# A change to a kernel

A Trainium2 kernel in raw Bass. Each change is traced through the code before it is run; then its result is given, and at the end why.

## The inputs

From the reference program:

~~~python
kernel_name = 'mk_flamingo_gated_d1_seqx_r2_4460f4'
~~~

The reference program's inputs, by name, type and shape:

~~~text
x: float32 [4, 1024, 512]
ctx_1024: float32 [4, 1024, 512]
g_xattn: float32 [1]
g_ffn: float32 [1]
L0_ffn_w_gate: float32 [1536, 512]
L0_ffn_w_up: float32 [1536, 512]
L0_ffn_w_down: float32 [512, 1536]
~~~

## The kernel

This version passes the check below. Parts that the changes do not touch are left out, as marked.

~~~python
from contextlib import ExitStack
import concourse.bass as bass
import numpy as np
from concourse import mybir
ALU = mybir.AluOpType
ACT = mybir.ActivationFunctionType
AX = mybir.AxisListType
F32 = mybir.dt.float32
F32R = mybir.dt.float32r
F16 = mybir.dt.float16
I16 = mybir.dt.int16
U16 = mybir.dt.uint16
RMAX = bass.bass_isa.ReduceOp.max
B, T, H, NH, HD, I = 4, 1024, 512, 16, 32, 1536
N = B * T
NT = N // 128
OT = I // 128
CC = H // 128
NCH = N // 512
MAGIC = 12582912.0
QMAX = 32767.0
SCALE = float(np.float32(1.0) / np.sqrt(np.float32(HD)))
NU = B * NH // 2
NPAIR = NU // 2
LEAD = 4
class Program:
    def __init__(self, nc, ctx):
        self.nc, self.ctx = nc, ctx
        self.q = {e: [] for e in ("pe", "act", "dve", "pool", "sp")}
        self.sems, self.count = {}, {}
        self.seen = {e: {} for e in self.q}
    def sem(self, name):
        if name not in self.sems:
            self.sems[name] = self.ctx.enter_context(self.nc.semaphore(name))
            self.count[name] = 0
        return self.sems[name]
    def wait(self, eng, waits):
        for t in waits:
            if t is None:
                continue
            name, value = t
            if self.seen[eng].get(name, 0) >= value:
                continue
            self.seen[eng][name] = value
            s = self.sems[name]
            self.q[eng].append(lambda e, s=s, value=value: e.wait_ge(s, value))
    def op(self, eng, fn, waits, sig=True):
        self.wait(eng, waits)
        if not sig:
            self.q[eng].append(fn)
            return None
        name = "s_" + eng
        s = self.sem(name)
        self.count[name] += 1
        self.q[eng].append(lambda e: fn(e).then_inc(s, 1))
        return (name, self.count[name])
    def dma(self, key, out, in_, *waits, eng="sp"):
        self.wait(eng, waits)
        s = self.sem("d_" + key)
        self.count["d_" + key] += 16
        self.q[eng].append(lambda e: e.dma_start(out, in_).then_inc(s, 16))
        return ("d_" + key, self.count["d_" + key])
    def barrier(self):
        now = [(n, v) for n, v in self.count.items()]
        for e in self.q:
            self.wait(e, now)
    def mm(self, o, l, r, start, stop, *w, sig=False, skip=False):
        return self.op("pe", lambda e: e.matmul(o, l, r, start=start, stop=stop, skip_group_check=skip), w, sig)
    def tr(self, o, i, ident, *w, sig=False):
        return self.op("pe", lambda e: e.transpose(o, i, ident), w, sig)
    def act(self, o, i, f, *w, scale=1.0, bias=0.0):
        return self.op("act", lambda e: e.activation(o, i, f, bias=bias, scale=scale), w)
    def tt(self, eng, o, a, b, op, *w, sig=True):
        return self.op(eng, lambda e: e.tensor_tensor(o, a, b, op), w, sig)
    def ts(self, eng, o, a, s1, s2, op0, op1, *w, sig=True):
        if op1 is None:
            return self.op(eng, lambda e: e.tensor_scalar(o, a, s1, None, op0), w, sig)
        return self.op(eng, lambda e: e.tensor_scalar(o, a, s1, s2, op0, op1), w, sig)
    def stt(self, o, a, s, b, op0, op1, *w):
        return self.op("dve", lambda e: e.scalar_tensor_tensor(o, a, s, b, op0, op1), w)
    def maxabs(self, o, i, *w):
        return self.op("dve", lambda e: e.tensor_reduce(o, i, AX.X, ALU.max, apply_absolute_value=True), w)
    def rowmax(self, o, i, *w):
        return self.op("dve", lambda e: e.tensor_reduce(o, i, AX.X, ALU.max), w)
    def rowmin(self, o, i, *w):
        return self.op("dve", lambda e: e.tensor_reduce(o, i, AX.X, ALU.min), w)
    def product_max(self, o, a, b, acc, *w):
        return self.op("dve", lambda e: e.tensor_tensor_reduce(out=o, in0=a, in1=b, scale=1.0, scalar=0.0, op0=ALU.mult,
                                                               op1=ALU.max, accum_out=acc), w)
    def recip(self, o, i, *w):
        return self.op("dve", lambda e: e.reciprocal(o, i), w)
    def copy(self, eng, o, i, *w):
        return self.op(eng, lambda e: e.tensor_copy(o, i), w)
    def fill(self, eng, o, v, *w):
        return self.op(eng, lambda e: e.memset(o, v), w)
class Arena:
    def __init__(self, nc):
        self.nc, self.at, self.end = nc, (nc.sbuf_base + 63) // 64 * 64, nc.sbuf_usable_end // 64 * 64
    def __call__(self, name, shape, dt):
        size = int(np.prod(shape[1:])) * {F32: 4, F32R: 4, F16: 2, I16: 2, U16: 2}[dt]
        t = self.nc.alloc_sbuf_tensor_at(name, shape, dt, offset=self.at)
        self.at += (size + 63) // 64 * 64
        assert self.at <= self.end, (name, self.at, self.end)
        return t
def flamingo_block_kernel(nc, x, ctx_in, gx, gf, wg, wu, wd, cos_d, sin_d, id_d, bias_d, out):
    with ExitStack() as ctx:
        P = Program(nc, ctx)
        A = Arena(nc)
# ... lines 109 to 111 left out
        def _(e):
            for f in P.q["sp"]:
                f(e)
        @block.tensor
        def _(e):
            for f in P.q["pe"]:
                f(e)
        @block.vector
        def _(e):
            for f in P.q["dve"]:
                f(e)
        @block.scalar
        def _(e):
            for f in P.q["act"]:
                f(e)
        @block.gpsimd
        def _(e):
            for f in P.q["pool"]:
                f(e)
def build(nc, ctx, P, A, x, ctx_in, gx, gf, wg, wu, wd, cos_d, sin_d, id_d, bias_d, out):
    x2_d = nc.dram_tensor("x2_scratch", (N, H), F32).ap()
    gate_d = nc.dram_tensor("gate_scratch", (OT, 128, N), F32).ap()
    up_d = nc.dram_tensor("up_scratch", (OT, 128, N), F32).ap()
    wt_d = [[nc.dram_tensor(f"wt{m}{j}_scratch", (128, OT, H), F16).ap() for j in range(2)] for m in range(3)]
# ... lines 136 to 138 left out
    out_rows = out.rearrange("b t c -> (b t) c")
    x2r = x2_d.rearrange("(b i p) c -> b p i c", b=B, p=128)
    quad = [ctx.enter_context(nc.psum_tensor(f"quad{i}", [128, 1024], F32)) for i in range(4)]
    slotb = quad[0:2]
    score = [quad[2][:, 0:512], quad[2][:, 512:1024]]
    odb = [quad[3][:, 0:512], quad[3][:, 512:1024]]
    ident = A("ident", [128, 128], F32)
    gg = A("gg", [128, 2], F32)
    tg = A("tg", [128, 2], F32)
    half = A("half", [128, 8], F32)
    mv1 = A("mv1", [128, NT, 2], F32)
# ... lines 150 to 158 left out
    mxg = A("mxg", [128, 48], F32)
    start_of_phase = A.at
    t_id = P.dma("id", ident[:, :], id_d)
    P.dma("g", gg[:, 0:1], gx.rearrange("(a n) -> a n", a=1).to_broadcast([128, 1]))
    t_g = P.dma("g", gg[:, 1:2], gf.rearrange("(a n) -> a n", a=1).to_broadcast([128, 1]))
    t_tg = P.act(tg[:, :], gg[:, :], ACT.Tanh, t_g)
    t_half = P.fill("pool", half[:, :], -0.5)
    NXL, NWL, NWQ, NP = 4, 4, 3, 3
    cos = A("cos", [128, 8, HD], F32)
    sin = A("sin", [128, 8, HD], F32)
    biasf = A("biasf", [32, T], F32)
    biasr = A("biasr", [32, T], F32R)
    ones = A("ones", [128, HD], F32)
    xg = [A(f"xg{i}", [128, 8, 128], F32) for i in range(4)]
    cg = [A(f"cg{i}", [128, 8, 128], F32) for i in range(4)]
    xn = A("xn", [128, 8, 128], F32)
    t1 = [A(f"t1{i}", [128, 8, 128], F32) for i in range(2)]
    t2 = A("t2", [128, 8, 128], F32)
    hi = [A(f"hi{i}", [128, T], F32R) for i in range(2)]
    lo = [A(f"lo{i}", [128, T], F32R) for i in range(2)]
    QA = [A(f"QA{i}", [128, 2 * T], F32R) for i in range(4)]
    KA = [A(f"KA{i}", [128, 2 * T], F32R) for i in range(4)]
    Pb = [A(f"P{i}", [128, 2, 512], F32) for i in range(NP)]
    odT = [A(f"odT{i}", [128, T], F32) for i in range(2)]
    rdn = [A(f"rdn{i}", [128, 8, 2], F32) for i in range(2)]
    x2s = [A(f"x2s{i}", [128, 8, 128], F32) for i in range(2)]
    cm = [A(f"cm{i}", [128, 16], F32) for i in range(2)]
    crow = [A(f"crow{i}", [16, 128], F32R) for i in range(2)]
    st1 = [A(f"st1{i}", [128, 6], F32) for i in range(2)]
    st2 = A("st2", [128, 8, 4, 6], F32)
    rmx = A("rmx", [128, 8, 4], F32)
    rmn = A("rmn", [128, 8, 4], F32)
    ya = [A(f"ya{i}", [128, 8], F32) for i in range(4)]
    xl = [A(f"xl{i}", [128, H], F32) for i in range(NXL)]
    wsc = A("wsc", [128, 12 * 16], F32)
    wrc = A("wrc", [128, 12 * 16], F32)
    wl = [A(f"wl{i}", [128, 512], F32) for i in range(NWL)]
    wq = [A(f"wq{i}", [128, 512], F32) for i in range(NWQ)]
    wh = [[A(f"wh{i}{j}", [128, 512], F16) for j in range(2)] for i in range(2)]
    end_of_attention = A.at
    P.dma("cs", cos[:, :, :], cos_d)
    t_cs = P.dma("cs", sin[:, :, :], sin_d)
    t_bf = P.dma("bias", biasf[:, :], bias_d)
    t_ones = P.fill("pool", ones[:, :], 1.0)
    slot_free = [None, None]
    slot_at = [0]
    def slot():
        k = slot_at[0] % 2
        slot_at[0] += 1
        return k, slotb[k]
# ... lines 209 to 212 left out
        t0 = P.tt("pool", nwt[1][:, :], nwt[0][:, :], half[:, :], ALU.pow, t, t_half)
# ... lines 214 to 219 left out
    xl_free = [None] * NXL
    st_free = [None, None]
    t_rs1 = [None] * B
    t_xl = {}
    def ln1_steps(first, last):
        a, z = 8 * first, 8 * last
        for n in range(a, z + 2):
            if n < z:
                k = n % NXL
                t_xl[n] = P.dma(f"xl{k}", xl[k][:, :], x_rows[128 * n:128 * n + 128, :], xl_free[k])
            if n >= a + 2:
                m = n - 2
                t = P.op("dve", lambda e, m=m: e.bn_stats(st1[m % 2][:, :], xl[m % NXL][:, :]), [t_xl[m], st_free[m % 2]])
                xl_free[m % NXL] = t
                st_free[m % 2] = P.op("dve", lambda e, m=m: e.bn_aggr(mv1[:, m, :], st1[m % 2][:, :]), [t])
                if m % 8 == 7:
                    t_rs1[m // 8] = rstd(mv1, rs1, m // 8, st_free[m % 2])
            yield
    wl_free = [None] * NWL
    wq_free = [None] * NWQ
    wh_free = [[None] * 2, [None] * 2]
    sc_free = [None]
    t_w = [[None] * 4 for _ in range(3)]
    n_w = [0]
    def w_tile(m, k):
        if m < 2:
            return (wg, wu)[m][128 * k:128 * k + 128, :]
        return wd[128 * (k // 3):128 * (k // 3) + 128, 512 * (k % 3):512 * (k % 3) + 512]
    def weight_steps(m):
        loaded, scaled = {}, {}
        def load(k):
            j = n_w[0] % NWL
            n_w[0] += 1
            loaded[k] = (j, P.dma(f"wl{j}", wl[j][:, :], w_tile(m, k), wl_free[j]))
# ... lines 254 to 262 left out
        t_rc = P.recip(wrc[:, :], wsc[:, :], t, sc_free[0])
# ... lines 264 to 269 left out
        yield
        t = P.ts("dve", wmx[:, 4 * m + 2:4 * m + 3], wmx[:, 4 * m + 1:4 * m + 2], 1.0 / 256.0, None, ALU.mult, None, t_mx)
        t = P.recip(wmx[:, 4 * m + 3:4 * m + 4], wmx[:, 4 * m + 2:4 * m + 3], t)
        t_sc = P.ts("dve", wsc[:, :], wsc[:, :], wmx[:, 4 * m + 3:4 * m + 4], None, ALU.mult, None, t)
        for k in range(14):
            if k + 2 < 12:
                load(k + 2)
            if k < 12:
                j, t = loaded[k]
                c = k % NWQ
                blk = wl[j][:, :].rearrange("p (b e) -> p b e", e=32)
                rb = wrc[:, 16 * k:16 * k + 16].unsqueeze(2).to_broadcast([128, 16, 32])
                sb = wsc[:, 16 * k:16 * k + 16].unsqueeze(2).to_broadcast([128, 16, 32])
                t = P.tt("dve", blk, blk, rb, ALU.mult, t, t_rc)
                t = P.ts("dve", wl[j][:, :], wl[j][:, :], MAGIC, MAGIC, ALU.add, ALU.subtract, t)
                t = P.tt("pool", wq[c][:, :].rearrange("p (b e) -> p b e", e=32), blk, sb, ALU.mult, t, t_sc, wq_free[c])
                wl_free[j] = t
                scaled[k] = t
                sc_free[0] = t
            if k >= 2:
                n = k - 2
                c, h = n % NWQ, n % 2
                s, ps = slot()
                for a in range(4):
                    tp = P.tr(ps[:, 128 * a:128 * a + 128], wq[c][:, 128 * a:128 * a + 128], ident[:, :],
                              scaled[n], slot_free[s], t_id, sig=a == 3)
                wq_free[c] = tp
# ... lines 297 to 299 left out
                for i, tw in ((0, th), (1, tl)):
                    if m < 2:
                        dst, src = wt_d[m][i][:, n, :], wh[h][i][:, :]
                    else:
                        ct, pc = n // 3, n % 3
                        dst = wt_d[m][i][:, 4 * pc:4 * pc + 4, 128 * ct:128 * ct + 128]
                        src = wh[h][i][:, :].rearrange("p (a n) -> p a n", a=4)
                    wh_free[h][i] = P.dma(f"wh{h}{i}", dst, src, tw)
                t_w[m] = wh_free[0] + wh_free[1]
            yield
    t_load = [None] * NPAIR
    xg_free = [None] * 4
    cg_free = [None] * 4
    t_rope = [[None, None] for _ in range(NPAIR)]
    xn_free = [None]
    t1_free = [None, None]
    t2_free = [None]
    hi_free = [None, None]
    def load_pair(p):
        b, g, k = p // 4, p % 4, p % 4
        c = slice(128 * g, 128 * g + 128)
        tb = P.dma(f"cg{k}", cg[k][:, :, :], cr[b, :, :, c], cg_free[k])
        ta = P.dma(f"xg{k}", xg[k][:, :, :], xr[b, :, :, c], xg_free[k])
        t_load[p] = (ta, tb)
    def normalize(p):
        b, k = p // 4, p % 4
        for i in range(8):
            n = 8 * b + i
            t = P.ts("dve", xn[:, i, :], xg[k][:, i, :], mv1[:, n, 0:1], rs1[:, n:n + 1], ALU.subtract, ALU.mult,
                     t_load[p][0], t_rs1[b], xn_free[0])
        return t
    def rope(p, w, ts_):
        src = cg[p % 4] if w else xn
        v = src[:, :, :].rearrange("p i (h d) -> p i h d", d=HD)
        o1 = t1[w][:, :, :].rearrange("p i (h d) -> p i h d", d=HD)
        o2 = t2[:, :, :].rearrange("p i (h d) -> p i h d", d=HD)
        cb = cos[:, :, :].unsqueeze(2).to_broadcast([128, 8, 4, HD])
        sb = sin[:, :, :].unsqueeze(2).to_broadcast([128, 8, 4, HD])
        ta = P.tt("pool", o1, v, cb, ALU.mult, ts_, t_cs, t1_free[w])
        P.tt("pool", o2[:, :, :, 0:16], v[:, :, :, 16:32], sb[:, :, :, 0:16], ALU.mult, t2_free[0])
        tb = P.tt("pool", o2[:, :, :, 16:32], v[:, :, :, 0:16], sb[:, :, :, 16:32], ALU.mult)
        t = P.tt("pool", t1[w][:, :, :], t1[w][:, :, :], t2[:, :, :], ALU.add, ta, tb)
        t2_free[0] = t
        if w == 0:
            xn_free[0] = tb
        t_rope[p][w] = t
    t_hl = [[None, None] for _ in range(NPAIR)]
    def transposed(p, w):
        s, ps = slot()
        for i in range(8):
            tp = P.tr(ps[:, 128 * i:128 * i + 128], t1[w][:, i, :], ident[:, :], t_rope[p][w], slot_free[s], t_id, sig=i == 7)
        t1_free[w] = tp
        th = P.act(hi[w][:, :], ps[:, :], ACT.Copy, tp, hi_free[w])
        tl = P.tt("dve", lo[w][:, :], ps[:, :], hi[w][:, :], ALU.subtract, th, hi_free[w])
        slot_free[s] = tl
        t_hl[p][w] = (th, tl)
    buf_free = [None] * 4
    t_stack = [None] * NU
    def stack(p):
        (qh, ql), (kh, kl) = t_hl[p]
        for j in range(2):
            u = 2 * p + j
            k = u % 4
            h0 = 2 * (u % 8)
            for a in range(2):
                r = slice(32 * (2 * j + a), 32 * (2 * j + a) + 32)
                c = slice(a * T, a * T + T)
                for w, dst, rows in ((0, QA[k], ((hi, qh), (hi, qh), (lo, ql))), (1, KA[k], ((hi, kh), (lo, kl), (hi, kh)))):
                    for n, (src, ts_) in enumerate(rows):
                        P.dma(f"st{k}", dst[32 * n:32 * n + 32, c].bitcast(F32), src[w][r, :].bitcast(F32), ts_, buf_free[k])
            for i in range(2):
                t = P.dma(f"st{k}", KA[k][96 + i:97 + i, :].bitcast(F32).rearrange("a (h t) -> a h t", h=2),
                          biasr[16 * i + h0:16 * i + h0 + 2, :].bitcast(F32), t_bias, *t_aux[k])
            t_stack[u] = t
        for w in range(2):
            hi_free[w] = t_stack[2 * p + 1]
    cm_free = [None, None]
    crow_free = [None, None]
    t_max = [None] * NU
    t_c = [None] * NU
    def max_step(u, s):
        qt, a = s // 2, s % 2
        k = u % 4
        sl, ps = slot()
        for c in range(2):
            tp = P.mm(ps[:, 512 * c:512 * c + 512], QA[k][0:98, a * T + 128 * qt:a * T + 128 * qt + 128],
                      KA[k][0:98, a * T + 512 * c:a * T + 512 * c + 512], True, True,
                      slot_free[sl], t_stack[u], *t_aux[k], sig=c == 1)
        t = P.rowmax(cm[u % 2][:, 8 * a + qt:8 * a + qt + 1], ps[:, :], tp, cm_free[u % 2])
        slot_free[sl] = t
        t_max[u] = t
    def row_of_maxima(u):
        k = u % 2
        sl, ps = slot()
        tp = P.mm(ps[0:16, 0:128], cm[k][:, :], ident[:, :], True, True, slot_free[sl], t_max[u], t_id, sig=True)
        cm_free[k] = tp
        t = P.act(crow[k][:, :], ps[0:16, 0:128], ACT.Copy, tp, crow_free[k], scale=-1.0)
        slot_free[sl] = t
        t_c[u] = P.dma(f"crow{k}", QA[u % 4][98:99, :].bitcast(F32).rearrange("a (n q) -> a n q", q=128),
                       crow[k][:, :].bitcast(F32), t, t_max[u])
        crow_free[k] = t_c[u]
    S_free = [None, None]
    P_free = [None] * NP
    OD_free = [None, None]
    od_out = [None, None]
    n_step = [0]
    t_od = {}
    def exp_step(u, s):
        qc, kt = s // 8, s % 8
        k = u % 4
        pb = n_step[0] % NP
        n_step[0] += 1
        te = []
        for a in range(2):
            tp = P.mm(score[a], KA[k][0:99, a * T + 128 * kt:a * T + 128 * kt + 128],
                      QA[k][0:99, a * T + 512 * qc:a * T + 512 * qc + 512], True, True,
                      S_free[a], t_c[u], sig=True)
            t = P.act(Pb[pb][:, a, :], score[a], ACT.Exp, tp, P_free[pb], scale=SCALE)
            S_free[a] = t
            te.append(t)
        if s == 15:
            buf_free[k] = tp
        return (u, qc, kt, pb, te)
    def pv_step(u, qc, kt, pb, te):
        p, j = u // 2, u % 2
        z = (2 * u + qc) % 2
        od = odb[z]
        for a in range(2):
            c = 32 * (2 * j + a)
            P.mm(od[32 * a:32 * a + 32, :], cg[p % 4][:, kt, c:c + 32], Pb[pb][:, a, :], kt == 0, kt == 7,
                 OD_free[z], *te, t_load[p][1], t_ones)
        for a in range(2):
            tp = P.mm(od[64 + 32 * a:96 + 32 * a, :], ones[:, :], Pb[pb][:, a, :], kt == 0, kt == 7, sig=a == 1)
        P_free[pb] = tp
        if kt == 7:
            if qc == 1 and j == 1:
                cg_free[p % 4] = tp
            t = P.act(odT[u % 2][:, 512 * qc:512 * qc + 512], od, ACT.Copy, tp, od_out[u % 2])
            OD_free[z] = t
            t_od[(u, qc)] = t
    x2s_free = [None, None]
    rdn_free = [None, None]
    t_x2 = {}
    t_store = [None] * NPAIR
    def post(u):
        p, j = u // 2, u % 2
        b, g, k = p // 4, p % 4, p % 4
        y = x2s[p % 2][:, :, 64 * j:64 * j + 64]
        sl, ps = slot()
        for i in range(8):
            tp = P.tr(ps[:, 128 * i:128 * i + 128], odT[u % 2][:, 128 * i:128 * i + 128], ident[:, :],
                      slot_free[sl], t_od[(u, 0)], t_od[(u, 1)], sig=i == 7)
        od_out[u % 2] = tp
        v = ps[:, :].rearrange("p (i c) -> p i c", c=128)
        t = P.recip(rdn[j][:, :, :], v[:, :, 64::32], tp, rdn_free[j])
        t = P.ts("dve", rdn[j][:, :, :], rdn[j][:, :, :], tg[:, 0:1], None, ALU.mult, None, t, t_tg)
        t = P.tt("dve", y.rearrange("p i (h d) -> p i h d", d=HD), v[:, :, 0:64].rearrange("p i (h d) -> p i h d", d=HD),
                 rdn[j][:, :, :].unsqueeze(3).to_broadcast([128, 8, 2, HD]), ALU.mult, t, x2s_free[p % 2])
        slot_free[sl] = t
        rdn_free[j] = t
        t_x2[u] = P.tt("pool", y, y, xg[k][:, :, 64 * j:64 * j + 64], ALU.add, t)
        if j == 1:
            xg_free[k] = t_x2[u]
            t_store[p] = P.dma(f"x2s{p % 2}", x2r[b, :, :, 128 * g:128 * g + 128], x2s[p % 2][:, :, :], t_x2[u - 1], t_x2[u])
    st2_free = [None]
    t_st2 = [None]
    def post_stats(p, part):
        g, y = p % 4, x2s[p % 2]
        if part < 2:
            for i in range(4 * part, 4 * part + 4):
                t = P.op("dve", lambda e, i=i: e.bn_stats(st2[:, i, g, :], y[:, i, :]), [t_x2[2 * p + 1], t_x2[2 * p], st2_free[0]])
        elif part == 2:
            t = P.rowmax(rmx[:, :, g], y[:, :, :], t_x2[2 * p + 1], st2_free[0])
        else:
            t = P.rowmin(rmn[:, :, g], y[:, :, :], t_x2[2 * p + 1], st2_free[0])
            x2s_free[p % 2] = t
        t_st2[0] = t
    t_ym = [None]
    ya_free = [None]
    def ln2(b):
        s = slice(8 * b, 8 * b + 8)
        for i in range(8):
            t = P.op("dve", lambda e, i=i: e.bn_aggr(mv2[:, 8 * b + i, :], st2[:, i, :, :].rearrange("p g s -> p (g s)")), [t_st2[0]])
        ta = P.rowmax(ya[0][:, :], rmx[:, :, :], t_st2[0], ya_free[0])
        tb = P.rowmin(ya[1][:, :], rmn[:, :, :], t_st2[0])
        st2_free[0] = tb
        tr = rstd(mv2, rs2, b, t)
        t = P.tt("dve", ya[2][:, :], ya[0][:, :], mv2[:, s, 0], ALU.subtract, ta, t)
        t = P.tt("dve", ya[3][:, :], mv2[:, s, 0], ya[1][:, :], ALU.subtract, tb)
        t = P.tt("dve", ya[0][:, :], ya[2][:, :], ya[3][:, :], ALU.max, t)
        t = P.tt("dve", ymax[:, s], ya[0][:, :], rs2[:, s], ALU.mult, t, tr)
        ya_free[0] = t
        t_ym[0] = t
    def side():
        for m in range(3):
            for _ in weight_steps(m):
                yield
                yield
    load_pair(0)
    rope(0, 1, t_load[0][1])
    for _ in ln1_steps(0, 1):
        pass
    rope(0, 0, normalize(0))
    transposed(0, 1)
    transposed(0, 0)
    t_bias = P.copy("dve", biasr[:, :], biasf[:, :], t_bf)
    t_aux = []
    for i in range(4):
        t_aux.append([P.fill("dve", QA[i][96:128, :].bitcast(F32), 1.0), P.fill("dve", KA[i][96:128, :].bitcast(F32), 1.0)])
    jobs = [ln1_steps(1, B), side()]
    def side_step():
        while jobs:
            try:
                next(jobs[0])
                return
            except StopIteration:
                jobs.pop(0)
    prev = None
    for U in range(-2, NU + 2):
        for s in range(16):
            m = U * 16 + s + 16 + LEAD
            if U % 2 == 0:
                p = (U + 4) // 2
                if p < NPAIR and s == 0:
                    load_pair(p)
                if p < NPAIR and s == 4:
                    while t_rs1[p // 4] is None:
                        side_step()
                    rope(p, 1, t_load[p][1])
                    rope(p, 0, normalize(p))
                if s == 1 and (U + 2) // 2 < NPAIR:
                    stack((U + 2) // 2)
            cur = exp_step(U, s) if 0 <= U < NU else None
            if U % 2 == 1 and s in (5, 10) and (U + 3) // 2 < NPAIR:
                transposed((U + 3) // 2, 1 if s == 5 else 0)
            if m % 16 == 1 and 0 < m // 16 <= NU:
                row_of_maxima(m // 16 - 1)
            if 0 <= m // 16 < NU:
                max_step(m // 16, m % 16)
            if prev is not None:
                pv_step(*prev)
            prev = cur
            if s == 3 and 1 <= U <= NU:
                post(U - 1)
            if U % 2 == 0 and 2 <= U <= NU:
                p = U // 2 - 1
                if s in (5, 6, 7, 8):
                    post_stats(p, s - 5)
                if s == 9 and p % 4 == 3:
                    ln2(p // 4)
            if U >= 0:
                side_step()
    while jobs:
        side_step()
    gq_at = A.end - 2 * OT * N
    gq = nc.alloc_sbuf_tensor_at("gq", [128, OT, N], I16, offset=gq_at)
    Wg = [nc.alloc_sbuf_tensor_at(f"Wg{i}", [128, OT, H], F16, offset=A.end - (2 - i) * 2 * OT * H) for i in range(2)]
    A.at = start_of_phase
    x_hi = A("x_hi", [128, CC, N], F16)
    x_lo = A("x_lo", [128, CC, N], F16)
    NEV, GW = 3, 1024
    ev = [A(f"ev{i}", [128, GW], F32) for i in range(NEV)]
    after_x = A.at
    NXF = 4
# ... lines 564 to 566 left out
    def scalar():
        k = n_qs[0]
        n_qs[0] += 1
        return qs[:, k:k + 1]
    def global_max(src, *w):
        a, b = red[2 * n_red[0]], red[2 * n_red[0] + 1]
        n_red[0] += 1
        t = P.rowmax(a[:, :], src, *w)
        t = P.op("pool", lambda e: e.partition_all_reduce(b[:, :], a[:, :], 128, RMAX), [t])
        return b, t
# ... lines 577 to 591 left out
    b0, t = global_max(ymax[:, :], t_ym[0])
# ... lines 593 to 602 left out
    def load_x(n):
        k = n % NXF
        t_xf[n] = P.dma(f"xf{k}", xf[k][:, :], x2_d[128 * n:128 * n + 128, :], xf_free[k], *end)
    def quant_x(n):
        k = n % NXF
        t = P.ts("dve", xf[k][:, :], xf[k][:, :], mv2[:, n, 0:1], rs2[:, n:n + 1], ALU.subtract, ALU.mult, t_xf[n])
        t_xt[n] = P.ts("dve", xf[k][:, :], xf[k][:, :], rx, MAGIC, ALU.mult, ALU.add, t, t_sx)
# ... lines 610 to 612 left out
        ps = quad[3][:, 512 * z:512 * z + 512]
# ... lines 614 to 616 left out
        src = ps.rearrange("p (a n) -> p a n", a=4)
# ... lines 618 to 663 left out
    A.at = after_x
    NGT, NSG = 3, 2
# ... lines 666 to 677 left out
    t_f2 = P.ts("dve", f2, sg, 1.0 / 65536.0, None, ALU.mult, None, t_sg)
    def view(n):
        return gq[:, n // 4, GW * (n % 4):GW * (n % 4) + GW]
    def load_gate(n):
        k = n % NGT
        t_gt[n] = P.dma(f"gt{k}", gt[k][:, :], gate_d[n // 4, :, GW * (n % 4):GW * (n % 4) + GW],
                        gt_free[k], t_gd[(n // 4, n % 4)], gate_done)
    def sigmoid(n, *w):
        k = n % NSG
        t = P.act(sgm[k][:, :], view(n), ACT.Sigmoid, t_gq[n], sgm_free[k], t_sg, scale=sg)
        t = P.ts("dve", sgq[k][:, :], sgm[k][:, :], 65536.0, 65535.0, ALU.mult, ALU.min, t, sgq_free[k])
        sgm_free[k] = t
        return t
# ... lines 691 to 701 left out
    def gate_b(n, r2, t_r2):
        k = n % NSG
        t = sigmoid(n)
        t = P.stt(view(n), sgq[k][:, :], r2, view(n), ALU.mult, ALU.mult, t, t_r2)
        sgq_free[k] = t
        t_gq[n] = t
    Wu_free = [gate_done, gate_done]
    t_wu = [None, None]
    def load_wu(ot):
        k = ot % 2
        for i in range(2):
            t_wu[k] = P.dma(f"Wu{k}", Wu[k][i][:, 0, :], wt_d[1][i][:, ot, :], Wu_free[k], xf_free[0], xf_free[1], xf_free[2], xf_free[3])
# ... lines 714 to 738 left out
    A.at = start_of_phase
    NUF, NUQ = 4, 2
# ... lines 741 to 748 left out
    NXR = 3
# ... lines 750 to 755 left out
    n_uf = [0]
    def load_up(key, ot, sl, w):
        k = n_uf[0] % NUF
        n_uf[0] += 1
        t_uf[key] = (k, P.dma(f"uf{k}", uf[k][:, 0:w], up_d[ot, :, sl], uf_free[k], *end))
    def load_product(n):
        load_up(n, n // 4, slice(GW * (n % 4), GW * (n % 4) + GW), GW)
# ... lines 763 to 781 left out
    def load_o(ch, ot):
        load_up((ch, ot), ot, slice(512 * ch, 512 * ch + 512), 512)
# ... lines 784 to 806 left out
    def load_xr(n):
        k = n % NXR
        t_xr[n] = P.dma(f"xr2{k}", xr2[k][:, :], x2_d[128 * n:128 * n + 128, :], xr_free[k], *end)
# ... lines 810 to 813 left out
        ps = quad[z // 2][:, 512 * (z % 2):512 * (z % 2) + 512]
        sl = slice(128 * i, 128 * i + 128)
# ... lines 816 to 838 left out
_INS = ['x', 'ctx_1024', 'g_xattn', 'g_ffn', 'L0_ffn_w_gate', 'L0_ffn_w_up', 'L0_ffn_w_down']
def constants():
    inv = (1.0 / np.float32(10000.0) ** (np.arange(0, HD, 2, dtype=np.float32) / np.float32(HD))).astype(np.float32)
    ang = np.outer(np.arange(T, dtype=np.float32), inv).astype(np.float32)
    ang = np.concatenate([ang, ang], axis=-1).astype(np.float64)
    cos, sin = np.cos(ang).astype(np.float32), np.sin(ang).astype(np.float32)
    sin[:, :HD // 2] *= -1
    tab = lambda a: np.ascontiguousarray(a.reshape(8, 128, HD).transpose(1, 0, 2))
    slope = 2.0 ** (-8.0 * np.arange(1, NH + 1) / NH)
    row = slope.astype(np.float32).astype(np.float64)[:, None] * (np.arange(T) - (T - 1))[None, :] / SCALE
    top = (row.astype(np.float32).view(np.uint32) & np.uint32(0xFFFFF000)).view(np.float32)
    rest = (row - top).astype(np.float32)
    return {"cos": tab(cos), "sin": tab(sin), "ident": np.eye(128, dtype=np.float32),
            "alibi": np.concatenate([top, rest], axis=0)}
def kernel(**inputs):
    import numpy as _np
    import concourse.bacc as _bacc
    from concourse import mybir as _mybir
    from concourse.bass_utils import run_bass_kernel_spmd as _run
    nc = _bacc.Bacc("TRN2", target_bir_lowering=False, num_devices=1)
    arrays, args = {}, []
    given = {n: _np.ascontiguousarray(inputs[n]) for n in _INS}
    for name, a in {**given, **constants()}.items():
        arrays[f"in_{name}_dram"] = a
        args.append(nc.dram_tensor(f"in_{name}_dram", a.shape, _mybir.dt.from_np(a.dtype), kind="ExternalInput").ap())
    args.append(nc.dram_tensor("out_0_dram", (B, T, H), _mybir.dt.float32, kind="ExternalOutput").ap())
    flamingo_block_kernel(nc, *args)
    r = _run(nc, [arrays], core_ids=[0])
    return r.results[0]["out_0_dram"]
~~~

## The check

Each version is built for the chip and then run in the instruction-level simulator with its race detector on. The run must end, and the outputs must be finite and agree with the reference within bounds. A version can fail by a data race, a semaphore race, a deadlock, NaN or inf, wrong values, a read of memory that it has not written, or a refusal by the build. The simulator fills memory that was never written with NaN and refuses most reads of bytes that still belong to an earlier tile.

## Change 1, to the kernel above

~~~diff
--- before.py
+++ after.py
@@ -20,9 +20,9 @@
 MAGIC = 12582912.0
 QMAX = 32767.0
 SCALE = float(np.float32(1.0) / np.sqrt(np.float32(HD)))
-NU = B * NH // 2
-NPAIR = NU // 2
-LEAD = 4
+NQ = B * NH // 4
+NHALF = 2 * NQ
+LEAD = 2
 class Program:
     def __init__(self, nc, ctx):
         self.nc, self.ctx = nc, ctx
@@ -141,7 +141,7 @@
     quad = [ctx.enter_context(nc.psum_tensor(f"quad{i}", [128, 1024], F32)) for i in range(4)]
     slotb = quad[0:2]
     score = [quad[2][:, 0:512], quad[2][:, 512:1024]]
-    odb = [quad[3][:, 0:512], quad[3][:, 512:1024]]
+    num, den = quad[3][:, 0:512], quad[3][:, 512:1024]
     ident = A("ident", [128, 128], F32)
     gg = A("gg", [128, 2], F32)
     tg = A("tg", [128, 2], F32)
@@ -163,14 +163,13 @@
     t_g = P.dma("g", gg[:, 1:2], gf.rearrange("(a n) -> a n", a=1).to_broadcast([128, 1]))
     t_tg = P.act(tg[:, :], gg[:, :], ACT.Tanh, t_g)
     t_half = P.fill("pool", half[:, :], -0.5)
-    NXL, NWL, NWQ, NP = 4, 4, 3, 3
+    NXL, NWL, NWQ, NP = 4, 3, 2, 4
     cos = A("cos", [128, 8, HD], F32)
     sin = A("sin", [128, 8, HD], F32)
-    biasf = A("biasf", [32, T], F32)
     biasr = A("biasr", [32, T], F32R)
     ones = A("ones", [128, HD], F32)
-    xg = [A(f"xg{i}", [128, 8, 128], F32) for i in range(4)]
-    cg = [A(f"cg{i}", [128, 8, 128], F32) for i in range(4)]
+    xg = [A(f"xg{i}", [128, 8, 128], F32) for i in range(3)]
+    cg = [A(f"cg{i}", [128, 8, 128], F32) for i in range(3)]
     xn = A("xn", [128, 8, 128], F32)
     t1 = [A(f"t1{i}", [128, 8, 128], F32) for i in range(2)]
     t2 = A("t2", [128, 8, 128], F32)
@@ -178,9 +177,11 @@
     lo = [A(f"lo{i}", [128, T], F32R) for i in range(2)]
     QA = [A(f"QA{i}", [128, 2 * T], F32R) for i in range(4)]
     KA = [A(f"KA{i}", [128, 2 * T], F32R) for i in range(4)]
-    Pb = [A(f"P{i}", [128, 2, 512], F32) for i in range(NP)]
-    odT = [A(f"odT{i}", [128, T], F32) for i in range(2)]
-    rdn = [A(f"rdn{i}", [128, 8, 2], F32) for i in range(2)]
+    Pb = [A(f"P{i}", [128, 4, 512], F32) for i in range(NP)]
+    Ps = [A(f"Ps{i}", [128, 4, 512], F32) for i in range(2)]
+    numT = A("numT", [128, 512], F32)
+    denT = A("denT", [128, 512], F32)
+    rdn = [A(f"rdn{i}", [128, 4, 4], F32) for i in range(2)]
     x2s = [A(f"x2s{i}", [128, 8, 128], F32) for i in range(2)]
     cm = [A(f"cm{i}", [128, 16], F32) for i in range(2)]
     crow = [A(f"crow{i}", [16, 128], F32R) for i in range(2)]
@@ -189,16 +190,17 @@
     rmx = A("rmx", [128, 8, 4], F32)
     rmn = A("rmn", [128, 8, 4], F32)
     ya = [A(f"ya{i}", [128, 8], F32) for i in range(4)]
-    xl = [A(f"xl{i}", [128, H], F32) for i in range(NXL)]
     wsc = A("wsc", [128, 12 * 16], F32)
     wrc = A("wrc", [128, 12 * 16], F32)
+    x_and_w = A.at
+    xl = [A(f"xl{i}", [128, H], F32) for i in range(NXL)]
+    A.at = x_and_w
     wl = [A(f"wl{i}", [128, 512], F32) for i in range(NWL)]
     wq = [A(f"wq{i}", [128, 512], F32) for i in range(NWQ)]
     wh = [[A(f"wh{i}{j}", [128, 512], F16) for j in range(2)] for i in range(2)]
     end_of_attention = A.at
     P.dma("cs", cos[:, :, :], cos_d)
     t_cs = P.dma("cs", sin[:, :, :], sin_d)
-    t_bf = P.dma("bias", biasf[:, :], bias_d)
     t_ones = P.fill("pool", ones[:, :], 1.0)
     slot_free = [None, None]
     slot_at = [0]
@@ -307,43 +309,46 @@
                     wh_free[h][i] = P.dma(f"wh{h}{i}", dst, src, tw)
                 t_w[m] = wh_free[0] + wh_free[1]
             yield
-    t_load = [None] * NPAIR
-    xg_free = [None] * 4
-    cg_free = [None] * 4
-    t_rope = [[None, None] for _ in range(NPAIR)]
+    t_load = [None] * NQ
+    xg_free = [None] * 3
+    cg_free = [None] * 3
+    t_rope = [[None, None] for _ in range(NQ)]
     xn_free = [None]
     t1_free = [None, None]
     t2_free = [None]
     hi_free = [None, None]
-    def load_pair(p):
-        b, g, k = p // 4, p % 4, p % 4
+    def load_quad(p):
+        b, g, k = p // 4, p % 4, p % 3
         c = slice(128 * g, 128 * g + 128)
         tb = P.dma(f"cg{k}", cg[k][:, :, :], cr[b, :, :, c], cg_free[k])
         ta = P.dma(f"xg{k}", xg[k][:, :, :], xr[b, :, :, c], xg_free[k])
         t_load[p] = (ta, tb)
     def normalize(p):
-        b, k = p // 4, p % 4
+        b, k = p // 4, p % 3
         for i in range(8):
             n = 8 * b + i
             t = P.ts("dve", xn[:, i, :], xg[k][:, i, :], mv1[:, n, 0:1], rs1[:, n:n + 1], ALU.subtract, ALU.mult,
                      t_load[p][0], t_rs1[b], xn_free[0])
         return t
     def rope(p, w, ts_):
-        src = cg[p % 4] if w else xn
+        src = cg[p % 3] if w else xn
         v = src[:, :, :].rearrange("p i (h d) -> p i h d", d=HD)
         o1 = t1[w][:, :, :].rearrange("p i (h d) -> p i h d", d=HD)
         o2 = t2[:, :, :].rearrange("p i (h d) -> p i h d", d=HD)
         cb = cos[:, :, :].unsqueeze(2).to_broadcast([128, 8, 4, HD])
         sb = sin[:, :, :].unsqueeze(2).to_broadcast([128, 8, 4, HD])
         ta = P.tt("pool", o1, v, cb, ALU.mult, ts_, t_cs, t1_free[w])
+        yield
         P.tt("pool", o2[:, :, :, 0:16], v[:, :, :, 16:32], sb[:, :, :, 0:16], ALU.mult, t2_free[0])
         tb = P.tt("pool", o2[:, :, :, 16:32], v[:, :, :, 0:16], sb[:, :, :, 16:32], ALU.mult)
+        yield
         t = P.tt("pool", t1[w][:, :, :], t1[w][:, :, :], t2[:, :, :], ALU.add, ta, tb)
         t2_free[0] = t
         if w == 0:
             xn_free[0] = tb
         t_rope[p][w] = t
-    t_hl = [[None, None] for _ in range(NPAIR)]
+        yield
+    t_hl = [[None, None] for _ in range(NQ)]
     def transposed(p, w):
         s, ps = slot()
         for i in range(8):
@@ -354,13 +359,12 @@
         slot_free[s] = tl
         t_hl[p][w] = (th, tl)
     buf_free = [None] * 4
-    t_stack = [None] * NU
+    t_stack = [[None, None] for _ in range(NQ)]
     def stack(p):
         (qh, ql), (kh, kl) = t_hl[p]
         for j in range(2):
-            u = 2 * p + j
-            k = u % 4
-            h0 = 2 * (u % 8)
+            k = 2 * (p % 2) + j
+            h0 = 4 * (p % 4) + 2 * j
             for a in range(2):
                 r = slice(32 * (2 * j + a), 32 * (2 * j + a) + 32)
                 c = slice(a * T, a * T + T)
@@ -370,104 +374,115 @@
             for i in range(2):
                 t = P.dma(f"st{k}", KA[k][96 + i:97 + i, :].bitcast(F32).rearrange("a (h t) -> a h t", h=2),
                           biasr[16 * i + h0:16 * i + h0 + 2, :].bitcast(F32), t_bias, *t_aux[k])
-            t_stack[u] = t
+            t_stack[p][j] = t
         for w in range(2):
-            hi_free[w] = t_stack[2 * p + 1]
+            hi_free[w] = t_stack[p][1]
     cm_free = [None, None]
     crow_free = [None, None]
-    t_max = [None] * NU
-    t_c = [None] * NU
-    def max_step(u, s):
-        qt, a = s // 2, s % 2
-        k = u % 4
+    t_max = [None] * NHALF
+    t_c = [[None, None] for _ in range(NHALF)]
+    def max_step(H, n):
+        p, qc, h, qt = H // 2, H % 2, n % 4, n // 4
+        j, a = h // 2, h % 2
+        k = 2 * (p % 2) + j
+        q0 = a * T + 512 * qc + 128 * qt
         sl, ps = slot()
         for c in range(2):
-            tp = P.mm(ps[:, 512 * c:512 * c + 512], QA[k][0:98, a * T + 128 * qt:a * T + 128 * qt + 128],
+            tp = P.mm(ps[:, 512 * c:512 * c + 512], QA[k][0:98, q0:q0 + 128],
                       KA[k][0:98, a * T + 512 * c:a * T + 512 * c + 512], True, True,
-                      slot_free[sl], t_stack[u], *t_aux[k], sig=c == 1)
-        t = P.rowmax(cm[u % 2][:, 8 * a + qt:8 * a + qt + 1], ps[:, :], tp, cm_free[u % 2])
+                      slot_free[sl], t_stack[p][j], *t_aux[k], sig=c == 1)
+        t = P.rowmax(cm[H % 2][:, 4 * h + qt:4 * h + qt + 1], ps[:, :], tp, cm_free[H % 2])
         slot_free[sl] = t
-        t_max[u] = t
-    def row_of_maxima(u):
-        k = u % 2
+        t_max[H] = t
+    def row_of_maxima(H):
+        p, qc, k = H // 2, H % 2, H % 2
         sl, ps = slot()
-        tp = P.mm(ps[0:16, 0:128], cm[k][:, :], ident[:, :], True, True, slot_free[sl], t_max[u], t_id, sig=True)
+        tp = P.mm(ps[0:16, 0:128], cm[k][:, :], ident[:, :], True, True, slot_free[sl], t_max[H], t_id, sig=True)
         cm_free[k] = tp
         t = P.act(crow[k][:, :], ps[0:16, 0:128], ACT.Copy, tp, crow_free[k], scale=-1.0)
         slot_free[sl] = t
-        t_c[u] = P.dma(f"crow{k}", QA[u % 4][98:99, :].bitcast(F32).rearrange("a (n q) -> a n q", q=128),
-                       crow[k][:, :].bitcast(F32), t, t_max[u])
-        crow_free[k] = t_c[u]
+        for j in range(2):
+            u = 2 * (p % 2) + j
+            for a in range(2):
+                q0 = a * T + 512 * qc
+                t_c[H][j] = P.dma(f"crow{k}", QA[u][98:99, q0:q0 + 512].bitcast(F32).rearrange("a (n q) -> a n q", q=128),
+                                  crow[k][8 * j + 4 * a:8 * j + 4 * a + 4, :].bitcast(F32), t, t_max[H])
+        crow_free[k] = t_c[H][1]
     S_free = [None, None]
-    P_free = [None] * NP
-    OD_free = [None, None]
-    od_out = [None, None]
+    P_free = [()] * NP
     n_step = [0]
-    t_od = {}
-    def exp_step(u, s):
-        qc, kt = s // 8, s % 8
-        k = u % 4
-        pb = n_step[0] % NP
-        n_step[0] += 1
-        te = []
-        for a in range(2):
-            tp = P.mm(score[a], KA[k][0:99, a * T + 128 * kt:a * T + 128 * kt + 128],
-                      QA[k][0:99, a * T + 512 * qc:a * T + 512 * qc + 512], True, True,
-                      S_free[a], t_c[u], sig=True)
-            t = P.act(Pb[pb][:, a, :], score[a], ACT.Exp, tp, P_free[pb], scale=SCALE)
-            S_free[a] = t
-            te.append(t)
-        if s == 15:
+    t_sum = {}
+    Ps_free = [None, None]
+    def scores(H, kt, h, pb):
+        p, qc, j, a = H // 2, H % 2, h // 2, h % 2
+        k = 2 * (p % 2) + j
+        tp = P.mm(score[a], KA[k][0:99, a * T + 128 * kt:a * T + 128 * kt + 128],
+                  QA[k][0:99, a * T + 512 * qc:a * T + 512 * qc + 512], True, True, S_free[a], t_c[H][j], sig=True)
+        t = P.act(Pb[pb][:, h, :], score[a], ACT.Exp, tp, *P_free[pb], scale=SCALE)
+        S_free[a] = t
+        if qc == 1 and kt == 7:
             buf_free[k] = tp
-        return (u, qc, kt, pb, te)
-    def pv_step(u, qc, kt, pb, te):
-        p, j = u // 2, u % 2
-        z = (2 * u + qc) % 2
-        od = odb[z]
-        for a in range(2):
-            c = 32 * (2 * j + a)
-            P.mm(od[32 * a:32 * a + 32, :], cg[p % 4][:, kt, c:c + 32], Pb[pb][:, a, :], kt == 0, kt == 7,
-                 OD_free[z], *te, t_load[p][1], t_ones)
-        for a in range(2):
-            tp = P.mm(od[64 + 32 * a:96 + 32 * a, :], ones[:, :], Pb[pb][:, a, :], kt == 0, kt == 7, sig=a == 1)
-        P_free[pb] = tp
+        return t
+    def pair_sum(H, n, b0, b1, t0, t1_):
+        t_sum[(H, n)] = P.tt("pool", Ps[n % 2][:, :, :], Pb[b0][:, :, :], Pb[b1][:, :, :], ALU.add, t0, t1_, Ps_free[n % 2])
+        for k in (b0, b1):
+            P_free[k] = P_free[k] + (t_sum[(H, n)],)
+    num_free, den_free = [None], [None]
+    numT_free, denT_free = [None], [None]
+    t_numT, t_denT = {}, {}
+    def pv_step(H, kt, pb, te):
+        p, qc = H // 2, H % 2
+        for h in range(4):
+            tp = P.mm(num[32 * h:32 * h + 32, :], cg[p % 3][:, kt, 32 * h:32 * h + 32], Pb[pb][:, h, :], kt == 0, kt == 7,
+                      num_free[0], te, t_load[p][1], sig=h == 3)
+        P_free[pb] = P_free[pb] + (tp,)
+        if kt % 2 == 1 and kt > 1:
+            n = (kt - 3) // 2
+            for h in range(4):
+                td = P.mm(den[32 * h:32 * h + 32, :], ones[:, :], Ps[n % 2][:, h, :], n == 0, False,
+                          den_free[0], t_sum[(H, n)], t_ones, sig=h == 3)
+            Ps_free[n % 2] = td
+        if kt >= 6:
+            for h in range(4):
+                tp = P.mm(den[32 * h:32 * h + 32, :], ones[:, :], Pb[pb][:, h, :], False, kt == 7, sig=h == 3)
+            P_free[pb] = (tp,)
         if kt == 7:
-            if qc == 1 and j == 1:
-                cg_free[p % 4] = tp
-            t = P.act(odT[u % 2][:, 512 * qc:512 * qc + 512], od, ACT.Copy, tp, od_out[u % 2])
-            OD_free[z] = t
-            t_od[(u, qc)] = t
+            if qc == 1:
+                cg_free[p % 3] = tp
+            num_free[0] = t_numT[H] = P.act(numT[:, :], num, ACT.Copy, tp, numT_free[0])
+            den_free[0] = t_denT[H] = P.act(denT[:, :], den, ACT.Copy, tp, denT_free[0])
     x2s_free = [None, None]
     rdn_free = [None, None]
     t_x2 = {}
-    t_store = [None] * NPAIR
-    def post(u):
-        p, j = u // 2, u % 2
-        b, g, k = p // 4, p % 4, p % 4
-        y = x2s[p % 2][:, :, 64 * j:64 * j + 64]
+    t_store = [None] * NQ
+    def post(H):
+        p, qc = H // 2, H % 2
+        b, g, k = p // 4, p % 4, p % 3
+        y = x2s[p % 2][:, 4 * qc:4 * qc + 4, :]
         sl, ps = slot()
         for i in range(8):
-            tp = P.tr(ps[:, 128 * i:128 * i + 128], odT[u % 2][:, 128 * i:128 * i + 128], ident[:, :],
-                      slot_free[sl], t_od[(u, 0)], t_od[(u, 1)], sig=i == 7)
-        od_out[u % 2] = tp
-        v = ps[:, :].rearrange("p (i c) -> p i c", c=128)
-        t = P.recip(rdn[j][:, :, :], v[:, :, 64::32], tp, rdn_free[j])
-        t = P.ts("dve", rdn[j][:, :, :], rdn[j][:, :, :], tg[:, 0:1], None, ALU.mult, None, t, t_tg)
-        t = P.tt("dve", y.rearrange("p i (h d) -> p i h d", d=HD), v[:, :, 0:64].rearrange("p i (h d) -> p i h d", d=HD),
-                 rdn[j][:, :, :].unsqueeze(3).to_broadcast([128, 8, 2, HD]), ALU.mult, t, x2s_free[p % 2])
+            src = (numT if i < 4 else denT)[:, 128 * (i % 4):128 * (i % 4) + 128]
+            tp = P.tr(ps[:, 128 * i:128 * i + 128], src, ident[:, :], slot_free[sl], t_numT[H], t_denT[H], sig=i == 7)
+        numT_free[0] = denT_free[0] = tp
+        v = ps[:, 0:512].rearrange("p (i h d) -> p i h d", i=4, d=HD)
+        d = ps[:, 512:1024].rearrange("p (i c) -> p i c", c=128)
+        t = P.recip(rdn[qc][:, :, :], d[:, :, 0::32], tp, rdn_free[qc])
+        t = P.ts("dve", rdn[qc][:, :, :], rdn[qc][:, :, :], tg[:, 0:1], None, ALU.mult, None, t, t_tg)
+        t = P.tt("dve", y.rearrange("p i (h d) -> p i h d", d=HD), v,
+                 rdn[qc][:, :, :].unsqueeze(3).to_broadcast([128, 4, 4, HD]), ALU.mult, t, x2s_free[p % 2])
         slot_free[sl] = t
-        rdn_free[j] = t
-        t_x2[u] = P.tt("pool", y, y, xg[k][:, :, 64 * j:64 * j + 64], ALU.add, t)
-        if j == 1:
-            xg_free[k] = t_x2[u]
-            t_store[p] = P.dma(f"x2s{p % 2}", x2r[b, :, :, 128 * g:128 * g + 128], x2s[p % 2][:, :, :], t_x2[u - 1], t_x2[u])
+        rdn_free[qc] = t
+        t_x2[H] = P.tt("pool", y, y, xg[k][:, 4 * qc:4 * qc + 4, :], ALU.add, t)
+        if qc == 1:
+            xg_free[k] = t_x2[H]
+            t_store[p] = P.dma(f"x2s{p % 2}", x2r[b, :, :, 128 * g:128 * g + 128], x2s[p % 2][:, :, :], t_x2[H - 1], t_x2[H])
     st2_free = [None]
     t_st2 = [None]
     def post_stats(p, part):
         g, y = p % 4, x2s[p % 2]
         if part < 2:
             for i in range(4 * part, 4 * part + 4):
-                t = P.op("dve", lambda e, i=i: e.bn_stats(st2[:, i, g, :], y[:, i, :]), [t_x2[2 * p + 1], t_x2[2 * p], st2_free[0]])
+                t = P.op("dve", lambda e, i=i: e.bn_stats(st2[:, i, g, :], y[:, i, :]), [t_x2[2 * p], t_x2[2 * p + 1], st2_free[0]])
         elif part == 2:
             t = P.rowmax(rmx[:, :, g], y[:, :, :], t_x2[2 * p + 1], st2_free[0])
         else:
@@ -491,21 +506,36 @@
         ya_free[0] = t
         t_ym[0] = t
     def side():
+        for i in range(NWL):
+            wl_free[i] = xl_free[i]
+        wq_free[0] = xl_free[NWL]
         for m in range(3):
             for _ in weight_steps(m):
                 yield
                 yield
-    load_pair(0)
-    rope(0, 1, t_load[0][1])
+    def prepare(p):
+        yield from rope(p, 1, t_load[p][1])
+        yield from rope(p, 0, normalize(p))
+    load_quad(0)
+    for _ in rope(0, 1, t_load[0][1]):
+        pass
     for _ in ln1_steps(0, 1):
         pass
-    rope(0, 0, normalize(0))
-    transposed(0, 1)
-    transposed(0, 0)
-    t_bias = P.copy("dve", biasr[:, :], biasf[:, :], t_bf)
+    for _ in rope(0, 0, normalize(0)):
+        pass
+    load_quad(1)
+    load_quad(2)
+    t = P.dma("bias", Pb[NP - 1][0:32, 0:2, :].rearrange("p a n -> p (a n)"), bias_d)
+    t_bias = P.copy("dve", biasr[:, :], Pb[NP - 1][0:32, 0:2, :].rearrange("p a n -> p (a n)"), t)
+    P_free[NP - 1] = (t_bias,)
     t_aux = []
     for i in range(4):
         t_aux.append([P.fill("dve", QA[i][96:128, :].bitcast(F32), 1.0), P.fill("dve", KA[i][96:128, :].bitcast(F32), 1.0)])
+    transposed(0, 1)
+    transposed(0, 0)
+    stack(0)
+    for _ in prepare(1):
+        pass
     jobs = [ln1_steps(1, B), side()]
     def side_step():
         while jobs:
@@ -515,40 +545,60 @@
             except StopIteration:
                 jobs.pop(0)
     prev = None
-    for U in range(-2, NU + 2):
-        for s in range(16):
-            m = U * 16 + s + 16 + LEAD
-            if U % 2 == 0:
-                p = (U + 4) // 2
-                if p < NPAIR and s == 0:
-                    load_pair(p)
-                if p < NPAIR and s == 4:
-                    while t_rs1[p // 4] is None:
-                        side_step()
-                    rope(p, 1, t_load[p][1])
-                    rope(p, 0, normalize(p))
-                if s == 1 and (U + 2) // 2 < NPAIR:
-                    stack((U + 2) // 2)
-            cur = exp_step(U, s) if 0 <= U < NU else None
-            if U % 2 == 1 and s in (5, 10) and (U + 3) // 2 < NPAIR:
-                transposed((U + 3) // 2, 1 if s == 5 else 0)
-            if m % 16 == 1 and 0 < m // 16 <= NU:
-                row_of_maxima(m // 16 - 1)
-            if 0 <= m // 16 < NU:
-                max_step(m // 16, m % 16)
-            if prev is not None:
-                pv_step(*prev)
-            prev = cur
-            if s == 3 and 1 <= U <= NU:
-                post(U - 1)
-            if U % 2 == 0 and 2 <= U <= NU:
-                p = U // 2 - 1
-                if s in (5, 6, 7, 8):
-                    post_stats(p, s - 5)
-                if s == 9 and p % 4 == 3:
-                    ln2(p // 4)
-            if U >= 0:
+    pending = []
+    for g in range(-8 - LEAD, 8 * NHALF + 10):
+        hf, s = g // 8, g % 8
+        m = g + 8 + LEAD
+        p, qc = hf // 2, hf % 2
+        inside = 0 <= hf < NHALF
+        if hf >= 0 and qc == 0 and s == 4 and 3 <= p + 2 < NQ:
+            load_quad(p + 2)
+        if hf >= 0 and qc == 0 and s == 6 and p + 2 < NQ:
+            while t_rs1[(p + 2) // 4] is None:
                 side_step()
+            pending.append(prepare(p + 2))
+        if pending and next(pending[0], True):
+            pending.pop(0)
+        if (g == -4 or (hf >= 0 and qc == 0 and s == 1 and p > 0)) and max(p, 0) + 1 < NQ:
+            if g == -4:
+                transposed(1, 1)
+                transposed(1, 0)
+            stack(max(p, 0) + 1)
+        if hf >= 0 and qc == 1 and s in (5, 7) and p + 2 < NQ:
+            transposed(p + 2, 1 if s == 5 else 0)
+        if inside:
+            pb = n_step[0] % NP
+            n_step[0] += 1
+            te = [scores(hf, s, 0, pb), scores(hf, s, 1, pb)]
+        hm, im = m // 8, m % 8
+        if 0 <= hm < NHALF:
+            max_step(hm, 2 * im)
+        if inside:
+            te.append(scores(hf, s, 2, pb))
+        if im == 0 and 1 <= hm <= NHALF:
+            row_of_maxima(hm - 1)
+        if 0 <= hm < NHALF:
+            max_step(hm, 2 * im + 1)
+        if inside:
+            te.append(scores(hf, s, 3, pb))
+        if prev is not None:
+            pv_step(*prev)
+        if inside:
+            P_free[pb] = ()
+            if s in (1, 3, 5):
+                pair_sum(hf, s // 2, prev[2], pb, prev[3], te[3])
+            prev = (hf, s, pb, te[3])
+        else:
+            prev = None
+        if s == 2 and 1 <= hf <= NHALF:
+            post(hf - 1)
+        if qc == 0 and 1 <= p <= NQ:
+            if s in (4, 5, 6, 7):
+                post_stats(p - 1, s - 4)
+        if qc == 1 and s == 0 and 1 <= p <= NQ and p % 4 == 0:
+            ln2(p // 4 - 1)
+        if hf >= 0:
+            side_step()
     while jobs:
         side_step()
     gq_at = A.end - 2 * OT * N
@@ -846,8 +896,9 @@
     tab = lambda a: np.ascontiguousarray(a.reshape(8, 128, HD).transpose(1, 0, 2))
     slope = 2.0 ** (-8.0 * np.arange(1, NH + 1) / NH)
     row = slope.astype(np.float32).astype(np.float64)[:, None] * (np.arange(T) - (T - 1))[None, :] / SCALE
-    top = (row.astype(np.float32).view(np.uint32) & np.uint32(0xFFFFF000)).view(np.float32)
-    rest = (row - top).astype(np.float32)
+    part = lambda a: (a.astype(np.float32).view(np.uint32) & np.uint32(0xFFFFF000)).view(np.float32)
+    top = part(row)
+    rest = part(row - top)
     return {"cos": tab(cos), "sin": tab(sin), "ident": np.eye(128, dtype=np.float32),
             "alibi": np.concatenate([top, rest], axis=0)}
 def kernel(**inputs):
~~~

### Trace

1. The diff, in order.
- Constants: NQ=16 quads of four heads, NHALF=32, LEAD=2.
- PSUM: `odb` becomes `num`, `den`, the two banks of quad[3].
- Ring sizes: NWL 4→3, NWQ 3→2, NP 3→4. `biasf` is dropped, and xg and cg go from four to three slots.
- SBUF: Pb grows to [128,4,512], Ps×2 is added, odT becomes numT/denT, and rdn changes shape.
- xl is laid over wl and wq[0] through `A.at = x_and_w`.
- `rope` becomes a generator, and load, normalize and stack go by quad, with k=2*(p%2)+j.
- max_step, row_of_maxima (four DMAs on `crow{k}`), scores, pair_sum, pv_step and post are rewritten per half.
- `side` hands xl_free over to wl_free and wq_free[0].
- The prologue stages the bias through Pb[3], and the main loop is new. The constant `rest` is truncated.

2. SBUF space. Printed attention tensors after the change:
- cos, sin, biasr and ones 6272; xg and cg 24576; xn, t1 and t2 16384; hi and lo 16384; QA and KA 65536; Pb 32768; Ps 16384; numT and denT 4096.
- rdn 128; x2s 8192; cm 128; crow 1024; st1 128; st2 768; rmx and rmn 256; ya 256; wsc and wrc 1536; wl 6144, wq 4096, wh 4096.
- That sums to 209152. The printed head tensors (ident 512, gg/tg/half/mv1/mxg 640) make 210304.
Against 212992 (208 KiB), 2688 bytes remain for lines 150 to 158, which are left out, and for the base. The total cannot be formed. The net growth is 8192, and nothing printed shows an overflow.

3. Quad slots. load_quad(p+2) at half 2p, s=4 uses slot (p-1)%3. cg_free was set by pv_step of half 2p-1, kt=7, issued at half 2p, s=0. xg_free was set by post(2p-1) at s=2. For p=14 the condition `p + 2 < NQ` is false. Reuse is covered by `cg_free[k]` and `xg_free[k]`.

4. Rope generator. prepare(p+2) starts at half 2p, s=6: w=1 work at s=6, s=7 and the next s=0; normalize and w=0 work at s=1, 2, 3; it ends at s=4. `transposed` runs at s=5 and s=7 of that half, so t_rope is filled. t2 stays guarded by `t2_free[0]`, and t1[w] by t1_free from the previous quad's transposes. For p=1, transposed(0,·) precedes prepare(1). Closed.

5. Does transposed overwrite hi while the j=0 stack DMAs still read it, since hi_free holds only t_stack[p][1]? Stack(0) comes before the loop. max_step at g=-10 makes PE wait t_stack[0][0], and g=-9 waits [0][1]; transposed(1,·) is at g=-4. The ACT write waits on a later PE instruction. In the steady state, stack(p+1) is at half 2p, s=1; its waits on PE are at s=6 and s=7, before half 2p+1, s=5. Closed by `t_stack[p][j]` in max_step.

6. Pb and Ps. At s=1, pair_sum(0) reads pb0 and pb1. P_free[pb0] becomes (pv, sum), and P_free[pb1] is (sum) then (sum, pv). Ps[0] is read by pv_step kt=3 at step 4, and rewritten by pair_sum(2) at s=5 under Ps_free[0]. kt=7 reads it again before the next half's s=1. The den chain is kt=3 (start, n=0), kt=5, kt=6 direct, kt=7 n=2, then direct with stop: pairs 0/1, 2/3, 4/5 plus 6 and 7, all eight. Each h has its own 32-partition quadrant, so `start` clears only its own bits, as the Trainium skill's PSUM page states. The ACT copies wait on the last PE write. Closed.

7. Bias staging: DMA into Pb[3], then the dve copy, with P_free[3]=(t_bias,) before the first Exp into it at s=3. Closed.

8. crow semaphore. Four DMAs per half increment `d_crow{k}`, and `t_c[H][0]` is the count after two of them. scores(H,0,0) waits for base+32 while all four may be in flight, and DMAs three and four can supply part of it. The Trainium skill's DMA page says that completion is not FIFO per issuing engine and that such a shared semaphore lets a wait pass early. PE has no earlier wait on the full count. This is a possible fault, dependent on DMA completion order.

9. xl over wl/wq. ln1_steps is the first job, and `side` copies xl_free only after it ends. wl[0..2] and wq[0] cover xl[0..3] exactly (6144+2048). The first overlay is guarded.

10. wl ring of 3 in weight_steps. At trip k, load(k+2) takes the slot of tile k-1, whose wl_free was set at trip k-1. This holds in the printed second loop; lines 254 to 269 are left out.

11. wq ring of 2 in the same loop. Is wq[c] read before it is rewritten? The printed order within trip k is: first `c = k % NWQ` and the pool write `P.tt("pool", wq[c]..., t, t_sc, wq_free[c])`; then `if k >= 2: n = k - 2; c, h = n % NWQ, n % 2`, PE transposes of wq[c], and `wq_free[c] = tp`.
- k=0: pool writes wq[0], waiting xl_free[3].
- k=1: pool writes wq[1].
- k=2: pool writes wq[0] again. wq_free[0] is still xl_free[3], as no transpose has been issued. Afterwards in the same trip PE gets the transposes of tile 0 from wq[0], waiting scaled[0].
With NWQ=3, tile 2 went to wq[2], and tile 3 to wq[0] under a wq_free set at trip 2. With NWQ=2 the lag of two trips equals the ring size.

12. Does anything else order them? The pool write of tile 2 waits for the dve rounding, t_sc and wq_free[0]: no PE token of tile 0's transposes. PE waits scaled[0], slot_free and t_id. slot_free is set by evacuations of earlier slot users, none of which depends on the tile 2 pool write, and no higher s_pool value than that write's is available for PE to have seen. The bytes at 6144–8192 of the overlay are thus written by Pool and read by PE with no semaphore either way. If PE is later, it transposes tile 2 in place of tile 0. The omitted lines 297 to 299 come after the transposes and cannot give the earlier pool write a wait.

13. A middle trip, k=7: pool writes wq[1] with wq_free[1] from tile 3's transposes (trip 5), while tile 5 in wq[1] is transposed only later in trip 7. The last write, k=11, does the same to tile 9. Every tile from 2 on collides, in all three matrices.

14. post: numT and denT are transposed into one slot; `d[:, :, 0::32]` gives [128,4,4], matching rdn. Operands are legal.

15. Ranking. The wq reuse is unordered on every schedule, first at tile 2 of the gate weights. The values it leaves could also be wrong, yet the unordered Pool write and PE read come before any comparison. The crow wait comes earlier in time, but needs out-of-order DMA completion to bite. A data race on wq is forecast.

Verdict before the run: it fails with a data race (chance of passing: 4 in 100).

### Result

The version failed with a semaphore race.

~~~text
SemaphoreRace: PE (I-2252) waits for semaphore $122 d_crow0 >= 32, which can be met by SP (I-277) (incremented it to 16), SP (I-278) (incremented it to 32) and also by SP (I-279) (incremented it to 48), SP (I-280) (incremented it to 64): on hardware the wait may pass after either.
~~~

## Trying a fix

Step 8 found it: PE's wait for `d_crow0` >= 32 is `t_c[H][0]`; SP's I-277 and I-278 are the counted DMAs, I-279 and I-280 the others. Both entries need the full count, 64 here. The `wq` fault of step 11 needs transposes one trip earlier.

~~~diff
--- before.py
+++ after.py
@@ -289,6 +289,6 @@
                 scaled[k] = t
                 sc_free[0] = t
-            if k >= 2:
-                n = k - 2
+            if 1 <= k < 13:
+                n = k - 1
                 c, h = n % NWQ, n % 2
                 s, ps = slot()
@@ -408,5 +408,5 @@
                 t_c[H][j] = P.dma(f"crow{k}", QA[u][98:99, q0:q0 + 512].bitcast(F32).rearrange("a (n q) -> a n q", q=128),
                                   crow[k][8 * j + 4 * a:8 * j + 4 * a + 4, :].bitcast(F32), t, t_max[H])
-        crow_free[k] = t_c[H][1]
+        t_c[H][0] = crow_free[k] = t_c[H][1]
     S_free = [None, None]
     P_free = [()] * NP
@@ -470,5 +470,5 @@
         t = P.ts("dve", rdn[qc][:, :, :], rdn[qc][:, :, :], tg[:, 0:1], None, ALU.mult, None, t, t_tg)
         t = P.tt("dve", y.rearrange("p i (h d) -> p i h d", d=HD), v,
-                 rdn[qc][:, :, :].unsqueeze(3).to_broadcast([128, 4, 4, HD]), ALU.mult, t, x2s_free[p % 2])
+                 rdn[qc][:, :, :].unsqueeze(3).to_broadcast([128, 4, 4, HD]), ALU.mult, t, x2s_free[p % 2], t_store[p - 2])
         slot_free[sl] = t
         rdn_free[qc] = t
~~~

The next `crow{k}` group follows an ACT wait on the full count. Tile k-2 is transposed at trip k-1, before trip k rewrites its `wq` slot. `t_store[p - 2]` orders the `x2s` rewrite after the store's read, which `x2s_free` omits; for the first two quads it is still None. No buffer grows. Left-out lines 254 to 269 and 297 to 299 could still depend on the old ring sizes or lag, but a pass is likelier. Chance of passing: 79 in 100.

The patched version passed the check.

The pass confirms that waiting for all four `crow{k}` DMAs removes the reported semaphore race, though the patched version was not run on a chip. It cures that fault. Given up: `scores` for heads 0 and 1 cannot start after the first two DMAs, and transposes trail the Pool write by one trip, not two. The `wq` and `x2s` edits were not tested alone. The forecast left lines 254 to 269 and 297 to 299 open.

## Why change 1 failed

An uncounted increment that can help meet the wait in place of a counted one races when it is ordered after neither the wait nor the counted increments. Here the third and fourth DMAs are ordered after neither, as SP issues all four with no wait between them. Before, one `crow{k}` DMA per unit was waited for whole, and `crow_free[k]` held back the next.

A chip could be harmed. By the Trainium skill's DMA page, HWDGE posts 16 − k at once: if k=4, 12 per DMA, 48 over four. PE could then read old `QA[k][98:99]`: the 1.0 fill, later earlier maxima.

The trace in hindsight. Step 8 found the real fault, with the right counts. Its close, "dependent on DMA completion order", was wrong, and step 15 then ranked the fault second on the same ground: "needs out-of-order DMA completion to bite". The checker reports that other increments can meet a wait, whatever order a run takes. The engine-count rule of the same skill page makes an early pass possible even with DMAs finishing in order.

The printed order also decided it. `row_of_maxima(0)` runs at g=-2 and the wait at g=0, while `side()` is the second job, behind `ln1_steps(1, B)`, so wq is touched much later.

The wq hazard of steps 11 to 13 stands by the code. No run reported it, and the patched version orders it.

Step 14 covered `post` too thinly. `x2s_free[p % 2] = t` omits `t_store[p]`, so the dve rewrite of x2s had no direct wait on the store DMA that reads it. The original kernel lacks that wait too, and it passed, so the missing wait alone is not shown to be a race. Within one ring a later packet's write comes after an earlier packet's read, so a later load that dve has waited for can order the store's read on the rings that both use. The patched version adds the wait.

To carry over. When one DMA is split into several on one semaphore, check that every wait asks for the total, unless the increments that it does not count are ordered after the wait or after the increments that it counts. Rank such a wait by when it is reached, not by how unlikely the completion order seems.
